# A change to a kernel

A Trainium2 kernel in raw Bass. Each change is traced through the code before it is run; then its result is given, and at the end why.

## The inputs

From the reference program:

~~~python
kernel_name = 'mk_adaln_d1_jaxref_r4_1d2b17'
_drawn_inputs = setup_inputs
def setup_inputs(seed: int=0):
    np.random.seed(seed)
    _w = jnp.asarray
    def _L0_attn_setup():
        import jax, jax.numpy as jnp
        import numpy as np
        HIDDEN = 1024
        HEAD_DIM = 128
        N_Q_HEADS = 32
        N_KV_HEADS = 8
        SLIDING_WINDOW = 256
        ROPE_THETA = 10000.0
        BATCH, SEQ = (1, 512)
        def _rope(t, pos):
            d = t.shape[-1]
            half = d // 2
            inv_freq = ROPE_THETA ** (-jnp.arange(half, dtype=jnp.float32) / half)
            ang = pos[:, None].astype(jnp.float32) * inv_freq[None, :]
            cos = jnp.cos(ang)[None, :, None, :]
            sin = jnp.sin(ang)[None, :, None, :]
            t1, t2 = (t[..., :half], t[..., half:])
            return jnp.concatenate([t1 * cos - t2 * sin, t1 * sin + t2 * cos], axis=-1)
        key = jax.random.key(seed)
        ks = jax.random.split(key, 5)
        w_scale = HIDDEN ** (-0.5)
        return {'x': jax.random.normal(ks[0], (BATCH, SEQ, HIDDEN), jnp.float32), 'wq': jax.random.normal(ks[1], (HIDDEN, N_Q_HEADS * HEAD_DIM), jnp.float32) * w_scale, 'wk': jax.random.normal(ks[2], (HIDDEN, N_KV_HEADS * HEAD_DIM), jnp.float32) * w_scale, 'wv': jax.random.normal(ks[3], (HIDDEN, N_KV_HEADS * HEAD_DIM), jnp.float32) * w_scale, 'wo': jax.random.normal(ks[4], (N_Q_HEADS * HEAD_DIM, HIDDEN), jnp.float32) * w_scale}
    _L0_attn_in = _L0_attn_setup()
    def _L0_ffn_setup():
        import jax, jax.numpy as jnp
        import numpy as np
        N_EXPERTS = 8
        TOP_K = 2
        D_MODEL = 1024
        RANK = 64
        key = jax.random.key(seed)
        k0, k1, k2, k3 = jax.random.split(key, 4)
        inputs = jax.random.normal(k0, (4, 512, D_MODEL), dtype=jnp.float32)
        gate_w = jax.random.normal(k1, (N_EXPERTS, D_MODEL), dtype=jnp.float32) * 0.02
        lora_A = jax.random.normal(k2, (N_EXPERTS, RANK, D_MODEL), dtype=jnp.float32) * 0.02
        lora_B = jax.random.normal(k3, (N_EXPERTS, D_MODEL, RANK), dtype=jnp.float32) * 0.02
        return {'inputs': inputs, 'gate_w': gate_w, 'lora_A': lora_A, 'lora_B': lora_B}
    _L0_ffn_in = _L0_ffn_setup()
    _L0_c = _w((lambda *s: np.random.randn(*s).astype(np.float32) * 0.05)(4, 1024))
    _L0_wmod = _w((lambda *s: np.random.randn(*s).astype(np.float32) * 0.05)(1024, 6 * 1024) * 1024 ** (-0.5))
    _d = {'L0_attn_x': _L0_attn_in['x'], 'L0_attn_wq': _L0_attn_in['wq'], 'L0_attn_wk': _L0_attn_in['wk'], 'L0_attn_wv': _L0_attn_in['wv'], 'L0_attn_wo': _L0_attn_in['wo'], 'L0_ffn_gate_w': _L0_ffn_in['gate_w'], 'L0_ffn_lora_A': _L0_ffn_in['lora_A'], 'L0_ffn_lora_B': _L0_ffn_in['lora_B'], 'L0_c': _L0_c, 'L0_wmod': _L0_wmod}
    _x0 = _d['L0_attn_x']
    _d['L0_attn_x'] = jax.random.normal(jax.random.fold_in(jax.random.key(seed), 1), (4, 512, 1024), dtype=_x0.dtype)
    del _x0
    return _d
def setup_inputs(seed=0):
    import zlib
    import numpy as np
    out = dict(_drawn_inputs(seed))
    spreads = {}
    factors = {'L0_ffn_gate_w': 3.524, 'L0_ffn_lora_A': 3.049, 'L0_ffn_lora_B': 3.055}
    for name, (base, spread) in spreads.items():
        noise = np.random.default_rng([zlib.crc32(name.encode()), seed]).standard_normal(out[name].shape)
        drawn = base * np.exp(spread * noise) if base else spread * noise
        out[name] = jnp.asarray(drawn.astype(out[name].dtype))
    for name, factor in factors.items():
        out[name] = (out[name] * factor).astype(out[name].dtype)
    return out
~~~

## The kernel

This version passes the check below. Parts that the changes do not touch are left out, as marked.

~~~python
from contextlib import ExitStack
import numpy as np
import concourse.bass as bass
from concourse import mybir
F32 = mybir.dt.float32
F32R = mybir.dt.float32r
U32 = mybir.dt.uint32
ALU = mybir.AluOpType
ACT = mybir.ActivationFunctionType
P = 128
BATCH, SEQ, D = 4, 512, 1024
HEADS, KV = 32, 8
GQ = HEADS // KV
HD = 128
WINDOW = 256
KT = D // P
QT = SEQ // P
UNITS = QT * GQ
SCALE = HD ** -0.5
EPS = 1e-5
E, R = 8, 64
ET = E * R // P
TILES = BATCH * QT
FAR = 3.0e38
NEG = -3.0e38
GROUPS = BATCH * KV
NC = 10
FAST_N = 256
LA = 3
LAG = 3
V_TURN = LA + 2
def key_tiles(i):
    return list(range(max(0, i - WINDOW // P), i + 1))
def constants():
# ... lines 35 to 42 left out
    return {
# ... lines 44 to 47 left out
        "iota": np.tile(np.arange(E, dtype=np.float32), (P, 1)),
    }
def adaln_block(nc, x, wq, wk, wv, wo, gate_w, lora_a, lora_b, c, wmod, cos, sin, mask, ident, iota, out):
    x_rows = x.rearrange("b s d -> (b s) d")
    out_rows = out.rearrange("b s d -> (b s) d")
    mod_d = nc.dram_tensor("mod_scratch", (6 * BATCH, D), F32, kind="Internal").ap()
    x1_d = nc.dram_tensor("x1_scratch", (BATCH * SEQ, D), F32, kind="Internal").ap()
    with ExitStack() as top:
        def sb(stack, name, shape, dt=F32):
            return stack.enter_context(nc.sbuf_tensor(name, shape, dt))
        def sem(name):
            return top.enter_context(nc.semaphore(name))
        bank = [top.enter_context(nc.psum_tensor(f"bank{i}", [P, 512], F32)) for i in range(8)]
        ident_t = sb(top, "ident_t", [P, P])
        modT = [sb(top, f"modT{l}", [P, BATCH, 2, KT]) for l in range(2)]
        modcur = sb(top, "modcur", [P, 1, 2, KT])
        barrier = sem("barrier")
        def plain(ins):
            return ins.wait_op(barrier, 5, "sem-ge")
        def phase_end(eng, k):
            eng.drain().then_inc(barrier, 1)
            eng.wait_ge(barrier, 5 * (k + 1))
        p0 = ExitStack()
        wm = [sb(p0, f"wm{i}", [P, KT, 512]) for i in range(2)]
        c_rows = sb(p0, "c_rows", [BATCH, D])
        c_sig = sb(p0, "c_sig", [BATCH, D])
        cT = sb(p0, "cT", [P, KT, BATCH])
        mrow = [sb(p0, f"mrow{i}", [BATCH, 512]) for i in range(2)]
        mabs = sb(p0, "mabs", [BATCH, 512])
        msgn = sb(p0, "msgn", [BATCH, 512])
        p0.close()
        NM = 6 * D // 512
        s_wm = [sem(f"s_wm{i}") for i in range(2)]
        s_c0 = sem("s_c0"); s_id = sem("s_id")
        s_sig = sem("s_sig"); s_v0 = sem("s_v0"); s_ct = sem("s_ct"); s_ctc = sem("s_ctc")
        s_mm0 = sem("s_mm0"); s_mr = sem("s_mr"); s_mt = sem("s_mt"); s_mc = sem("s_mc"); s_md = [sem("s_md0"), sem("s_md1")]
        def is_gate(j):
            return (j // 2) % 3 == 2
        def p0_sp(eng):
            eng.dma_start(ident_t[:], ident).then_inc(s_id, 16)
            eng.dma_start(c_rows[:], c).then_inc(s_c0, 16)
            for j in range(NM):
                if j >= 2:
                    eng.wait_ge(s_mm0, j - 1)
                eng.dma_start(wm[j % 2][:], wmod[:, j * 512:(j + 1) * 512].rearrange("(k p) n -> p k n", p=P)).then_inc(s_wm[j % 2], 16)
        def p0_act(eng):
            eng.wait_ge(s_c0, 16)
            eng.activation(c_sig[:], c_rows[:], ACT.Exp, scale=-1.0).then_inc(s_sig, 1)
            gates = 0
            for j in range(NM):
                eng.wait_ge(s_mm0, j + 1)
                if not is_gate(j):
                    if j >= 2 and not is_gate(j - 2):
                        eng.wait_ge(s_mt, sum(not is_gate(q) for q in range(j - 1)))
                    if j >= 2 and is_gate(j - 2):
                        eng.wait_ge(s_md[j % 2], 16 * sum(is_gate(q) for q in range(j % 2, j - 1, 2)))
                    eng.activation(mrow[j % 2][:], bank[j % 2][0:BATCH, :], ACT.Copy).then_inc(s_mr, 1)
                else:
                    eng.wait_ge(s_v0, v0_done[j])
                    q = j // 2 * BATCH
                    eng.dma_start(mod_d[q:q + BATCH, (j % 2) * 512:(j % 2 + 1) * 512], mrow[j % 2][:]).then_inc(s_md[j % 2], 16)
            for i in range(2):
                eng.wait_ge(s_md[i], 16 * sum(is_gate(q) for q in range(i, NM, 2)))
        v0_done, at = {}, 3
        for j in range(NM):
            at += 6 if is_gate(j) else 1
            v0_done[j] = at
        def p0_dve(eng):
            eng.wait_ge(s_sig, 1)
            eng.tensor_scalar(c_sig[:], c_sig[:], 1.0, None, ALU.add).then_inc(s_v0, 1)
            eng.wait_ge(s_v0, 1)
            eng.reciprocal(c_sig[:], c_sig[:]).then_inc(s_v0, 1)
            eng.wait_ge(s_v0, 2)
            eng.tensor_tensor(c_rows[:], c_rows[:], c_sig[:], ALU.mult).then_inc(s_v0, 1)
            eng.wait_ge(s_ct, 1)
            eng.tensor_copy(cT[:], bank[2][:, 0:KT * BATCH].rearrange("p (k b) -> p k b", b=BATCH)).then_inc(s_ctc, 1)
            turned = 0
            for j in range(NM):
                part, half = divmod(j, 2)
                if is_gate(j):
                    eng.wait_ge(s_mm0, j + 1)
                    if j >= 2 and not is_gate(j - 2):
                        eng.wait_ge(s_mt, turned)
                    v = v0_done[j] - 6
                    acc = bank[j % 2][0:BATCH, :]
                    steps = [
                        lambda: eng.tensor_scalar(mabs[:], acc, -1.0, None, ALU.mult),
                        lambda: eng.tensor_tensor(mabs[:], mabs[:], acc, ALU.max),
                        lambda: eng.tensor_scalar(mabs[:], mabs[:], 0.25, None, ALU.max),
                        lambda: eng.tensor_scalar(msgn[:], acc, 0.0, 2.0, ALU.is_ge, ALU.mult),
                        lambda: eng.tensor_scalar(msgn[:], msgn[:], -1.0, None, ALU.add),
                        lambda: eng.tensor_tensor(mrow[j % 2][:], msgn[:], mabs[:], ALU.mult),
                    ]
                    for n, step in enumerate(steps):
                        eng.wait_ge(s_v0, v + n)
                        step().then_inc(s_v0, 1)
                else:
                    turned += 1
                    eng.wait_ge(s_mt, turned)
                    src = bank[2 + turned % 2][:, 0:4 * BATCH].rearrange("p (k b) -> p b k", b=BATCH)
                    dst = modT[part // 3][:, :, part % 3, half * 4:half * 4 + 4]
                    eng.tensor_scalar(dst, src, float(part % 3), None, ALU.add).then_inc(s_v0, 1)
            eng.wait_ge(s_v0, v0_done[NM - 1])
        def p0_pe(eng):
            eng.wait_ge(s_id, 16)
            eng.wait_ge(s_v0, 3)
            for k in range(KT):
                m = eng.transpose(bank[2][:, k * BATCH:(k + 1) * BATCH], c_rows[:, k * P:(k + 1) * P], ident_t[0:BATCH, 0:BATCH])
            m.then_inc(s_ct, 1)
            eng.wait_ge(s_ctc, 1)
            turned = 0
            def turn(j):
                nonlocal turned
                if is_gate(j):
                    return
                turned += 1
                eng.wait_ge(s_mr, turned)
                if turned >= 3:
                    prev = [q for q in range(NM) if not is_gate(q)][turned - 3]
                    eng.wait_ge(s_v0, v0_done[prev])
                for k in range(4):
                    m = eng.transpose(bank[2 + turned % 2][:, k * BATCH:(k + 1) * BATCH], mrow[j % 2][:, k * P:(k + 1) * P],
                                      ident_t[0:BATCH, 0:BATCH])
                m.then_inc(s_mt, 1)
            for j in range(NM):
                eng.wait_ge(s_wm[j % 2], 16 * (j // 2 + 1))
                if j >= 2:
                    if is_gate(j - 2):
                        eng.wait_ge(s_v0, v0_done[j - 2])
                    else:
                        eng.wait_ge(s_mr, sum(not is_gate(q) for q in range(j - 1)))
                for k in range(KT):
                    m = eng.matmul(bank[j % 2][0:BATCH, :], cT[:, k, :], wm[j % 2][:, k, :], start=k == 0, stop=k == KT - 1)
                m.then_inc(s_mm0, 1)
                if j:
                    turn(j - 1)
            turn(NM - 1)
        p1 = ExitStack()
        def sl(pair, f):
            return tuple(f(t) for t in pair)
        def split_pair(stack, name, shape):
            return sb(stack, name + "_hi", shape, F32R), sb(stack, name + "_lo", shape, F32R)
        w_o = split_pair(p1, "w_o", [P, GQ, D])
        qo = split_pair(p1, "qo", [P, GQ, SEQ])
# ... lines 192 to 196 left out
        hT = split_pair(p1, "hT", [P, KT, SEQ])
# ... lines 198 to 200 left out
        rotated = [sb(p1, f"rotated{i}", [P, SEQ]) for i in range(2)]
# ... lines 202 to 214 left out
            xb = sb(a, "xb", [P, QT, D])
# ... lines 216 to 219 left out
        s_split = sem("s_split")
        s_proj = sem("s_proj")
        s_wo = sem("s_wo")
# ... lines 223 to 233 left out
        LN_STEPS = 3 * QT + 8
        s_wor = sem("s_wor")
# ... lines 236 to 247 left out
        def load_chunk(eng, slot, j, g):
            src, pat, kw = chunk_source(j, g)
            dst = stage[slot][:]
            if pat:
                dst = dst.rearrange(pat, **kw)
            eng.dma_start(dst, src).then_inc(s_stage[slot], 16)
        def p1_sp(eng):
            for t, src in ((cos_t, cos), (sin_t, sin), (mask_t, mask)):
                eng.dma_start(t[:], src).then_inc(s_cst, 16)
            load_chunk(eng, 0, 5, 0)
            with eng.Fori(0, GROUPS) as n:
                for j in range(NC):
                    eng.wait_ge(s_split, 10 * n + j + 1)
                    load_chunk(eng, (1 + j) % 2, j, (n + 1) % KV if j == 5 else n % KV)
        s_hi = sem("s_hi")
        def chunk(j):
            slot = (1 + j) % 2
# ... lines 265 to 276 left out
        def act_chunk(eng, n, j):
            slot, dst, src = chunk(j)
            if j == 0:
                eng.wait_ge(s_proj, 6 * n + 1)
            elif j == 5:
                eng.wait_ge(s_proj, 6 * n + 2)
            elif j == 6:
                eng.wait_ge(s_wo, 8 * n + 1)
            eng.wait_ge(s_stage[slot], 16 * (5 * n + (1 + j) // 2 + 1))
            eng.activation(dst[0], src, ACT.Copy).then_inc(s_hi, 1)
        def pool_chunk(eng, n, j):
            slot, dst, src = chunk(j)
            eng.wait_ge(s_hi, 10 * n + j + 2)
            eng.tensor_tensor(dst[1], src, dst[0].bitcast(F32), ALU.subtract).then_inc(s_split, 1)
        def first_chunk(eng, pool):
            slot, dst, src = chunk(5)
            if pool:
                eng.wait_ge(s_hi, 1)
                eng.tensor_tensor(dst[1], src, dst[0].bitcast(F32), ALU.subtract).then_inc(s_split, 1)
            else:
                eng.wait_ge(s_stage[slot], 16)
                eng.activation(dst[0], src, ACT.Copy).then_inc(s_hi, 1)
        def p1_pool(eng):
            eng.sem_inc(s_split, 1)
            first_chunk(eng, True)
            with eng.Fori(0, GROUPS) as n:
                for j in range(NC):
                    pool_chunk(eng, n, j)
        def mm3(eng, o, st, mv_, start, stop):
            eng.matmul(o, st[0], mv_[0], start=start, stop=False)
            eng.matmul(o, st[0], mv_[1], start=False, stop=False)
            return eng.matmul(o, st[1], mv_[0], start=False, stop=stop)
        def pe_project(eng, n, name, w, cols, bk, waits):
            bank_free(eng, n, name)
            for k in range(KT):
                if k in waits:
                    eng.wait_ge(*waits[k])
                m = mm3(eng, bank[bk][:], sl(w, lambda t: t[:, k, cols]), sl(hT, lambda t: t[:, k, :]), k == 0, k == KT - 1)
            m.then_inc(s_proj, 1)
        SBANK = [bank[2], bank[3], bank[4]]
        def pe_wo(eng, n, half):
            t, c = divmod(half, 2)
            if half == 0:
                eng.wait_ge(s_split, 10 * n + 12)
            if c == 0:
                eng.wait_ge(s_ol, QT * n + t + 1)
            if half >= 3:
                eng.wait_ge(s_wor, 8 * n + half - 1)
            for h in range(GQ):
                m = mm3(eng, SBANK[half % 3][:], sl(qo, lambda q: q[:, h, t * P:(t + 1) * P]),
                        sl(w_o, lambda w: w[:, h, c * 512:(c + 1) * 512]), h == 0, h == GQ - 1)
            m.then_inc(s_wo, 1)
        OBANK = [bank[7], bank[1]]
        def pe_scores(eng, n, u):
            i, h = divmod(u, GQ)
            kts = key_tiles(i)
            if i == 0:
                eng.wait_ge(s_qk, 5 * n + 2 + h)
            if u >= 3:
                eng.wait_ge(s_msk, UNITS * n + u - 2)
            cols = max(P * len(kts), FAST_N)
            mm3(eng, SBANK[u % 3][:, 0:cols], sl(qo, lambda q: q[:, h, i * P:(i + 1) * P]),
                sl(kt_, lambda k: k[:, kts[0] * P:kts[0] * P + cols]), True, True).then_inc(s_S, 1)
        def pe_turn(eng, n, u):
            eng.wait_ge(s_nrm[u % GQ], QT * n + u // GQ + 1)
# ... lines 342 to 346 left out
        def pe_values(eng, n, i):
            eng.wait_ge(s_ptl, UNITS * n + GQ * (i + 1))
            if i == 0:
                eng.wait_ge(s_v, n + 2)
            elif i >= 2:
                eng.wait_ge(s_ol, QT * n + i - 1)
# ... lines 353 to 356 left out
        K_AT = (1, 2, 3, 4, 5, 6, 13, 14)
        def pe_attention(eng, n, next_k):
            for u in range(UNITS):
                if u + LA < UNITS:
                    pe_scores(eng, n, u + LA)
                if next_k and u in K_AT:
                    k = K_AT.index(u)
                    if k == 0:
                        eng.wait_ge(s_split, 10 * n + 8)
                    m = mm3(eng, bank[0][:], sl(w_k, lambda t: t[:, k, :]), sl(hT, lambda t: t[:, k, :]), k == 0, k == KT - 1)
                    if k == KT - 1:
                        m.then_inc(s_proj, 1)
                pe_turn(eng, n, u)
                if u == 1:
                    eng.wait_ge(s_act, 7 * n + 6)
                    for t in range(QT):
                        m = eng.transpose(bank[7][:, t * P:(t + 1) * P], swapped[1][:, t * P:(t + 1) * P], ident_t[:])
                    m.then_inc(s_vt, 1)
                if u % GQ == 1 and GQ < u < UNITS - GQ:
                    pe_values(eng, n, u // GQ - 1)
            for i in (QT - 2, QT - 1):
                pe_values(eng, n, i)
        def pe_first_k(eng, n, b):
            eng.wait_ge(s_wor, 8 * n + 1)
            eng.wait_ge(s_split, 10 * n + 2)
            for k in range(KT):
                eng.wait_ge(s_h, KT * b + k + 1)
                m = mm3(eng, bank[0][:], sl(w_k, lambda t: t[:, k, :]), sl(hT, lambda t: t[:, k, :]), k == 0, k == KT - 1)
            m.then_inc(s_proj, 1)
        def pe_qv(eng, n):
            for h in range(GQ):
                waits = {2 * q: (s_split, 10 * n + 4 + q) for q in range(4)} if h == 0 else {}
                pe_project(eng, n, f"Q{h}", w_q, slice(h * HD, (h + 1) * HD), 1 - h % 2, waits)
            eng.wait_ge(s_wor, 8 * n + 1)
            for u in range(LA):
                pe_scores(eng, n, u)
            pe_project(eng, n, "V", w_v, slice(0, HD), 1, {})
        def pe_ln_turn(eng, b1):
            for k in range(KT):
                if k == 0:
                    eng.wait_ge(s_xn, QT * b1 + QT)
                if k >= 2:
                    eng.wait_ge(s_lna, KT * b1 + k - 1)
                for t in range(QT):
                    m = eng.transpose(bank[5 + k % 2][:, t * P:(t + 1) * P], xb[:, t, k * P:(k + 1) * P], ident_t[:])
                m.then_inc(s_lnT, 1)
        def p1_pe(eng):
            eng.sem_inc(s_proj, 1)
            eng.sem_inc(s_wo, 1)
            pe_ln_turn(eng, 0)
            with eng.Fori(0, BATCH) as b:
                pe_first_k(eng, KV * b, b)
                pe_qv(eng, KV * b)
                with eng.Fori(1, KV) as g:
                    n = b * KV + g
                    pe_attention(eng, n - 1, True)
                    for half in range(8):
                        pe_wo(eng, n - 1, half)
                    pe_qv(eng, n)
                n = b * KV + (KV - 1)
                pe_attention(eng, n, False)
                for half in range(6):
                    pe_wo(eng, n, half)
                pe_ln_turn(eng, b + 1)
                for half in range(6, 8):
                    pe_wo(eng, n, half)
        OUT_STEP = {GQ * i + GQ + 1 + LAG: i for i in range(QT - 2)}
        def act_rope(eng, n, r):
            slot = r % 2
            eng.wait_ge(s_dve, 5 * n + r + 1)
# ... lines 427 to 430 left out
            eng.activation(swapped[slot][0:half, :], bk[half:HD, :], ACT.Copy)
            eng.activation(swapped[slot][half:HD, :], bk[0:half, :], ACT.Copy).then_inc(s_act, 1)
            if r:
                act_chunk(eng, n, 5 + r)
            dst = kt_[0][:] if r == 0 else qo[0][:, r - 1, :]
            eng.wait_ge(s_ra, 5 * n + r + 1)
            eng.activation(dst, rotated[slot][:], ACT.Copy).then_inc(s_rh, 1)
        def act_project(eng, n):
            for j in (0, 1):
                act_chunk(eng, n, j)
            act_rope(eng, n, 0)
            for j in (2, 3, 4, 5):
                act_chunk(eng, n, j)
            for r in range(1, 1 + GQ):
                act_rope(eng, n, r)
        def act_attention(eng, n, b):
            for s in range(UNITS + LAG):
                if s == LA:
                    eng.wait_ge(s_proj, 6 * n + 7)
                    eng.wait_ge(s_qk, 5 * n + 4)
                    eng.activation(swapped[1][:], bank[1][:], ACT.Copy).then_inc(s_act, 1)
                if s == V_TURN:
                    eng.wait_ge(s_vt, n + 1)
                    eng.activation(v_[0][:], bank[7][:].rearrange("p (t d) -> p t d", d=HD), ACT.Copy).then_inc(s_act, 1)
                u = s - LAG
                if 0 <= u < UNITS:
                    i, h = divmod(u, GQ)
                    eng.wait_ge(s_T, UNITS * n + u + 1)
                    if h == 0 and i >= 2:
                        eng.wait_ge(s_pv, QT * n + i - 1)
                    if u == 0:
                        eng.wait_ge(s_x1, 16 * QT * b + 16)
                    nk = len(key_tiles(i))
                    eng.activation(pT[i % 2][0][:, 0:nk, h * P:(h + 1) * P],
                                   bank[5 + u % 2][:, 0:nk * P].rearrange("p (b q) -> p b q", q=P), ACT.Copy).then_inc(s_pth, 1)
                if s < UNITS:
                    w = P * len(key_tiles(s // GQ))
                    tile = prob[:, s % GQ, 0:w]
                    eng.wait_ge(s_msk, UNITS * n + s + 1)
                    eng.activation(tile, tile, ACT.Exp, bias=nbias[:, s:s + 1], scale=-1.0,
                                   accum_out=rowsum[:, s:s + 1]).then_inc(s_exp, 1)
                if s in OUT_STEP:
                    act_outputs(eng, n, OUT_STEP[s])
            for i in (QT - 2, QT - 1):
                act_outputs(eng, n, i)
        def act_outputs(eng, n, i):
            eng.wait_ge(s_pv, QT * n + i + 1)
            eng.activation(qo[0][:, :, i * P:(i + 1) * P], OBANK[i % 2][:].rearrange("p (h q) -> p h q", q=P), ACT.Copy).then_inc(s_oh, 1)
        def act_load_x(eng, b, tiles):
            for t in tiles:
                eng.dma_start(xb[:, t, :], x_rows[bass.ds(b * SEQ + t * P, P), :]).then_inc(s_xb[t], 16)
        def act_ln(eng, b1):
            eng.wait_ge(s_ln, LN_STEPS * b1 + LN_VAR)
            eng.activation(lnv[:, 1, :], lnv[:, 0, :], ACT.Sqrt).then_inc(s_sq, 1)
            for k in range(KT):
                eng.wait_ge(s_lnT, KT * b1 + k + 1)
                if k == 0:
                    eng.wait_ge(s_mc1, b1 + 1)
                if k >= 2:
                    eng.wait_ge(s_h, KT * b1 + k - 1)
                eng.activation(rotated[k % 2][:], bank[5 + k % 2][:], ACT.Identity, bias=modcur[:, 0, 0, k:k + 1],
                               scale=modcur[:, 0, 1, k:k + 1]).then_inc(s_lna, 1)
                eng.wait_ge(s_lna, KT * b1 + k + 1)
                eng.activation(hT[0][:, k, :], rotated[k % 2][:], ACT.Copy).then_inc(s_lnh, 1)
        def p1_act(eng):
            eng.sem_inc(s_x1, 16)
            act_load_x(eng, 0, range(QT))
            first_chunk(eng, False)
            act_ln(eng, 0)
            with eng.Fori(0, BATCH) as b:
                act_project(eng, KV * b)
                with eng.Fori(1, KV) as g:
                    n = b * KV + g
                    act_attention(eng, n - 1, b)
                    act_project(eng, n)
                n = b * KV + (KV - 1)
                act_attention(eng, n, b)
                act_load_x(eng, (b + 1) % BATCH, range(QT))
                eng.dma_start(ga_t[:], mod_d[bass.ds(2 * BATCH + b, 1), :].broadcast_to([P, D])).then_inc(s_ga, 16)
                act_ln(eng, b + 1)
                act_load_x(eng, b, range(QT))
                for t in range(QT):
                    eng.wait_ge(s_fin, 2 * QT * b + 2 * t + 2)
                    eng.dma_start(x1_d[bass.ds(b * SEQ + t * P, P), :], xb[:, t, :]).then_inc(s_x1, 16)
            eng.wait_ge(s_x1, 16 * TILES + 16)
        LN_VAR = 3 * QT + 1
        def dve_rope(eng, n, r):
            slot = r % 2
            bk = bank[0 if r % 2 == 0 else 1]
            eng.wait_ge(s_proj, 6 * n + 2 + r)
            eng.tensor_tensor(rotated[slot][:], bk[:], cos_t[:], ALU.mult).then_inc(s_dve, 1)
            eng.wait_ge(s_act, 7 * n + r + 1)
            eng.tensor_tensor(swapped[slot][:], swapped[slot][:], sin_t[:], ALU.mult).then_inc(s_rs, 1)
            eng.wait_ge(s_rs, 5 * n + r + 1)
            eng.wait_ge(s_dve, 5 * n + r + 1)
            eng.tensor_tensor(rotated[slot][:], rotated[slot][:], swapped[slot][:], ALU.add).then_inc(s_ra, 1)
            eng.wait_ge(s_rh, 5 * n + r + 1)
            eng.wait_ge(s_ra, 5 * n + r + 1)
            hi, lo = (kt_[0][:], kt_[1][:]) if r == 0 else (qo[0][:, r - 1, :], qo[1][:, r - 1, :])
            eng.tensor_tensor(lo, rotated[slot][:], hi.bitcast(F32), ALU.subtract).then_inc(s_qk, 1)
        def dve_wo(eng, n, half):
            t, cc = divmod(half, 2)
            eng.wait_ge(s_wo, 8 * n + half + 2)
            a = acc[:, t, cc * 512:(cc + 1) * 512]
            eng.tensor_tensor(a, SBANK[half % 3][:], a, ALU.add).then_inc(s_wor, 1)
        def dve_outputs(eng, n, i):
            eng.wait_ge(s_oh, QT * n + i + 1)
            o = OBANK[i % 2][:].rearrange("p (h q) -> p h q", q=P)
            eng.tensor_tensor(qo[1][:, :, i * P:(i + 1) * P], o, qo[0][:, :, i * P:(i + 1) * P].bitcast(F32),
                              ALU.subtract).then_inc(s_ol, 1)
        def dve_attention(eng, n):
            for s in range(UNITS + LAG):
# ... lines 543 to 550 left out
                if 0 <= u < UNITS:
# ... lines 552 to 555 left out
                    eng.tensor_tensor(lo, bank[5 + u % 2][:, 0:nk * P].rearrange("p (b q) -> p b q", q=P), hi.bitcast(F32),
                                      ALU.subtract).then_inc(s_ptl, 1)
                if 1 <= s < UNITS + 1:
                    eng.wait_ge(s_exp, UNITS * n + s)
                    eng.reciprocal(rrow[:, s - 1:s], rowsum[:, s - 1:s]).then_inc(s_rl, 1)
                    eng.wait_ge(s_rl, UNITS * n + s)
                    tile = prob[:, (s - 1) % GQ, 0:P * len(key_tiles((s - 1) // GQ))]
                    eng.tensor_scalar(tile, tile, rrow[:, s - 1:s], None, ALU.mult).then_inc(s_nrm[(s - 1) % GQ], 1)
                if s == V_TURN:
                    eng.wait_ge(s_act, 7 * n + 7)
                    eng.tensor_tensor(v_[1][:], bank[7][:].rearrange("p (t d) -> p t d", d=HD), v_[0][:].bitcast(F32),
                                      ALU.subtract).then_inc(s_v, 1)
                if s - 1 in OUT_STEP:
                    dve_outputs(eng, n, OUT_STEP[s - 1])
            for i in (QT - 2, QT - 1):
                dve_outputs(eng, n, i)
        def ln_ops(eng, xt, st, mv_, lv, steps, base, semaphore, ntile, wait_x, wait_sq, fill):
            cnt = [0]
            def do(ins):
                cnt[0] += 1
                ins.then_inc(semaphore, 1)
            def after():
                eng.wait_ge(semaphore, base + cnt[0])
            for t in range(ntile):
                wait_x(t)
                do(plain(eng.bn_stats(st[:, t, 0, :], xt(t)[:, 0:512])))
                do(eng.bn_stats(st[:, t, 1, :], xt(t)[:, 512:1024]))
                after()
                do(plain(eng.bn_aggr(mv_[:, t, :], st[:, t, :, :].rearrange("p a s -> p (a s)"))))
                fill(t)
            after()
            do(eng.tensor_scalar(lv[:, 0, :], mv_[:, :, 1], EPS, None, ALU.add))
            wait_sq()
            do(eng.reciprocal(lv[:, 1, :], lv[:, 1, :])); after()
            do(eng.tensor_tensor(lv[:, 2, :], lv[:, 1, :], lv[:, 1, :], ALU.mult)); after()
            do(eng.tensor_tensor(lv[:, 2, :], lv[:, 2, :], lv[:, 0, :], ALU.mult)); after()
            do(eng.tensor_scalar(lv[:, 2, :], lv[:, 2, :], -0.5, 1.5, ALU.mult, ALU.add)); after()
            do(eng.tensor_tensor(lv[:, 3, :], lv[:, 2, :], lv[:, 1, :], ALU.mult)); after()
            do(eng.tensor_scalar(lv[:, 4, :], mv_[:, :, 0], -1.0, None, ALU.mult)); after()
            do(eng.tensor_tensor(lv[:, 5, :], lv[:, 4, :], lv[:, 3, :], ALU.mult)); after()
            assert cnt[0] == steps, cnt
        def dve_ln(eng, b1, b, xloads, fill, fill2):
            eng.tensor_copy(modcur[:, 0, :, :], modT[0][:, bass.ds(b, 1), :, :].rearrange("p o s k -> p (o s) k")).then_inc(s_mc1, 1)
            ln_ops(eng, lambda t: xb[:, t, :], stats, mv, lnv, LN_STEPS, LN_STEPS * b1, s_ln, QT,
                   lambda t: eng.wait_ge(s_xb[t], 16 * xloads), lambda: eng.wait_ge(s_sq, b1 + 1), fill)
            for t in range(QT):
                eng.tensor_scalar(xb[:, t, :], xb[:, t, :], lnv[:, 3, t:t + 1], lnv[:, 5, t:t + 1], ALU.mult, ALU.add).then_inc(s_xn, 1)
            fill2()
            for k in range(KT):
                eng.wait_ge(s_lnh, KT * b1 + k + 1)
                eng.tensor_tensor(hT[1][:, k, :], rotated[k % 2][:], hT[0][:, k, :].bitcast(F32), ALU.subtract).then_inc(s_h, 1)
        def p1_dve(eng):
            eng.sem_inc(s_v, 1)
            eng.sem_inc(s_wor, 1)
            eng.memset(acc[:], 0.0).then_inc(s_acc0, 1)
            eng.wait_ge(s_cst, 48)
            dve_ln(eng, 0, 0, 1, lambda t: None, lambda: None)
            with eng.Fori(0, BATCH) as b:
                for r in range(1 + GQ):
                    dve_rope(eng, KV * b, r)
                with eng.Fori(1, KV) as g:
                    n = b * KV + g
                    dve_attention(eng, n - 1)
                    eng.wait_ge(s_acc0, b + 1)
                    dve_wo(eng, n - 1, 0)
                    dve_rope(eng, n, 0)
                    for half in range(1, 8):
                        dve_wo(eng, n - 1, half)
                    for r in range(1, 1 + GQ):
                        dve_rope(eng, n, r)
                n = b * KV + (KV - 1)
                dve_attention(eng, n)
                def fill2():
                    dve_wo(eng, n, 4)
                    dve_wo(eng, n, 5)
                dve_ln(eng, b + 1, (b + 1) % BATCH, 2 * b + 2, lambda t: dve_wo(eng, n, t), fill2)
                dve_wo(eng, n, 6)
                dve_wo(eng, n, 7)
                eng.wait_ge(s_ga, 16 * b + 16)
                eng.wait_ge(s_wor, 8 * n + 9)
                for t in range(QT):
                    eng.tensor_tensor(acc[:, t, :], acc[:, t, :], ga_t[:], ALU.mult).then_inc(s_fin, 1)
                    eng.wait_ge(s_fin, 2 * QT * b + 2 * t + 1)
                    eng.wait_ge(s_xb[t], 16 * (2 * b + 3))
                    eng.tensor_tensor(xb[:, t, :], xb[:, t, :], acc[:, t, :], ALU.add).then_inc(s_fin, 1)
                eng.wait_ge(s_fin, 2 * QT * b + 2 * QT)
                eng.memset(acc[:], 0.0).then_inc(s_acc0, 1)
        p2 = ExitStack()
        SLOTS = 4
        def tile_slot(buf, t):
            return buf[:, bass.ds(t % SLOTS, 1), :].rearrange("p o d -> p (o d)")
# ... lines 647 to 681 left out
        NTURN = KT + 2 * ET + 1
        LN2_STEPS = 3 + 8
        GATE = 9
# ... lines 685 to 692 left out
        def p2_sp(eng):
            eng.wait_ge(s_proj, 6 * GROUPS + 1)
            eng.dma_start(a_in[:], lora_a.rearrange("(c e) r d -> (e r) c d", e=2)).then_inc(t_in, 16)
            for e in range(E):
                eng.dma_start(b_in[:, :, e, :], lora_b[e].rearrange("(k p) r -> p k r", p=P)).then_inc(t_in, 16)
            eng.dma_start(g_in[:], gate_w).then_inc(t_in, 16)
            eng.dma_start(iota_t[:], iota).then_inc(t_in, 16)
        def p2_sp_tiles(eng):
            eng.sem_inc(t_out, 16)
            for t in range(3):
                if t == 2:
                    eng.wait_ge(t_x1[0], 16)
                    eng.wait_ge(t_gb[0], 16)
                p2_load(eng, t, t % 2)
            def body(t, slot, ld):
                eng.wait_ge(t_x1[slot], 16 * ld)
                eng.wait_ge(t_gb[slot], 16 * ld)
                p2_load(eng, t + 2, slot)
                p2_store(eng, t - 1)
            tile_pairs(eng, body)
            for t in (TILES - 2, TILES - 1):
                p2_store(eng, t)
            for s in (t_x1[0], t_gb[0]):
                eng.wait_ge(s, 16 * (TILES // 2 + 1))
            eng.wait_ge(t_out, 16 * TILES + 16)
        T_IN = 16 * (3 + E)
        def p2_load(eng, t, slot):
            eng.dma_start(tile_slot(x1, t), x1_d[bass.ds(t % TILES * P, P), :]).then_inc(t_x1[slot], 16)
            eng.dma_start(tile_slot(gb, t), mod_d[bass.ds(5 * BATCH + t % TILES // QT, 1), :].broadcast_to([P, D])).then_inc(t_gb[slot], 16)
# ... lines 722 to 725 left out
        def p2_act_ln(eng, t, slot):
            eng.wait_ge(t_ln, LN2_STEPS * t + 4)
            eng.activation(lnv2[:, 1, :], lnv2[:, 0, :], ACT.Sqrt).then_inc(t_sq, 1)
# ... lines 729 to 751 left out
        def p2_act(eng):
            for n, (src, dst, w) in enumerate(turned_weights()):
                eng.wait_ge(t_T, n + 1)
                eng.activation(dst[0], bank[n % 2][:, 0:w * len(src)], ACT.Copy).then_inc(t_hi, 1)
            p2_act_ln(eng, 0, 0)
            p2_act_h(eng, 0, 0)
            p2_act_ln(eng, 1, 1)
            p2_act_mid(eng, 0)
            p2_act_h(eng, 1, 1)
            p2_act_u(eng, 0)
            def body(t, slot, ld):
                p2_act_ln(eng, t + 1, 1 - slot)
                p2_act_mid(eng, t)
                p2_act_h(eng, t + 1, 1 - slot)
                p2_act_u(eng, t)
            tile_pairs(eng, body)
            t = TILES - 1
            p2_act_mid(eng, t)
            p2_act_u(eng, t)
# ... lines 771 to 784 left out
            def do(ins):
                cnt[0] += 1
                ins.then_inc(t_gate, 1)
                eng.wait_ge(t_gate, base + cnt[0])
# ... lines 789 to 827 left out
        def p2_pool(eng):
            p2_pool_h(eng, 0, 0)
            p2_pool_h(eng, 1, 1)
            def body(t, slot, ld):
                p2_pool_h(eng, t + 1, 1 - slot)
                p2_pool_y(eng, t - 1, 1 - slot, ld if slot == 1 else ld - 1)
            tile_pairs(eng, body)
            p2_pool_y(eng, TILES - 2, 0, TILES // 2)
            p2_pool_y(eng, TILES - 1, 1, TILES // 2)
        def p2_dve(eng):
            for n, (src, dst, w) in enumerate(turned_weights()):
                eng.wait_ge(t_hi, n + 1)
                eng.tensor_tensor(dst[1], bank[n % 2][:, 0:w * len(src)], dst[0].bitcast(F32), ALU.subtract).then_inc(t_lo, 1)
            eng.wait_ge(t_in, T_IN)
            p2_dve_ln(eng, 0, 0, 1)
            p2_dve_ln(eng, 1, 1, 1)
            p2_dve_gate(eng, 0)
            p2_dve_u(eng, 0)
            def body(t, slot, ld):
                p2_dve_ln(eng, t + 1, 1 - slot, ld + (1 if slot == 1 else 0))
                p2_dve_gate(eng, t)
                p2_dve_y(eng, t - 1, 1 - slot, ld if slot == 1 else ld - 1)
                p2_dve_u(eng, t)
            tile_pairs(eng, body)
            t = TILES - 1
            p2_dve_gate(eng, t)
            p2_dve_y(eng, t - 1, 0, TILES // 2)
            p2_dve_u(eng, t)
            p2_dve_y(eng, t, 1, TILES // 2)
        def p2_pe(eng):
# ... lines 858 to 865 left out
            def turn(t):
                eng.wait_ge(t_xn, t + 1)
                if not (isinstance(t, int) and t == 0):
                    eng.wait_ge(t_aff, 2 * t)
                for half in range(2):
                    for k in range(4 * half, 4 * half + 4):
                        m = eng.transpose(bank[6 + half][:, (k % 4) * P:(k % 4 + 1) * P], xn2[:, k * P:(k + 1) * P], ident_t[:])
                    m.then_inc(t_hT, 1)
            def up(t, slot):
# ... lines 875 to 881 left out
                for k in range(KT):
                    if k == KT // 2:
                        eng.wait_ge(t_lg, t + 1)
                        plain(eng.transpose(bank[3][:, 0:E], lgT[:], ident_t[0:E, 0:E])).then_inc(t_GT, 1)
                    m = mm3(eng, bank[2][:], sl(h2[slot], lambda h: h[:, k, :]), sl(aT, lambda a: a[:, k, :]), k == 0, k == KT - 1)
                m.then_inc(t_U, 1)
# ... lines 888 to 912 left out
            down(TILES - 2)
            turn_u(TILES - 1)
            down(TILES - 1)
        block = top.enter_context(nc.Block())
        @block.sync
        def _(eng):
            p0_sp(eng); phase_end(eng, 0)
            p1_sp(eng)
            for i, s in enumerate(s_stage):
                eng.wait_ge(s, 16 * (5 * GROUPS + 1 - i))
            p2_sp(eng)
            phase_end(eng, 1)
            p2_sp_tiles(eng)
        @block.gpsimd
        def _(eng):
            phase_end(eng, 0)
            p1_pool(eng); phase_end(eng, 1)
            p2_pool(eng)
        @block.scalar
        def _(eng):
            p0_act(eng); phase_end(eng, 0)
            p1_act(eng); phase_end(eng, 1)
            p2_act(eng)
        @block.vector
        def _(eng):
            p0_dve(eng); phase_end(eng, 0)
            p1_dve(eng); phase_end(eng, 1)
            for s, credit in ((t_h2, 1), (t_us, 1), (t_ul, 1), (t_UT, 1), (t_y, 2)):
                eng.sem_inc(s, credit)
            p2_dve(eng)
        @block.tensor
        def _(eng):
            p0_pe(eng); phase_end(eng, 0)
            p1_pe(eng); phase_end(eng, 1)
            p2_pe(eng)
_INS = {"L0_attn_x": "x", "L0_attn_wq": "wq", "L0_attn_wk": "wk", "L0_attn_wv": "wv", "L0_attn_wo": "wo",
        "L0_ffn_gate_w": "gate_w", "L0_ffn_lora_A": "lora_a", "L0_ffn_lora_B": "lora_b", "L0_c": "c", "L0_wmod": "wmod"}
def kernel(**inputs):
    from concourse import bacc
    from concourse.bass_utils import run_bass_kernel_spmd
# ... lines 953 to 955 left out
    for name, a in given.items():
        arrays[f"in_{name}"] = a
        args[name] = nc.dram_tensor(f"in_{name}", a.shape, mybir.dt.from_np(a.dtype), kind="ExternalInput").ap()
    args["out"] = nc.dram_tensor("out", (BATCH, SEQ, D), F32, kind="ExternalOutput").ap()
# ... lines 960 to 963 left out
~~~

## The check

Each version is built for the chip and then run in the instruction-level simulator with its race detector on. The run must end, and the outputs must be finite and agree with the reference within bounds. A version can fail by a data race, a semaphore race, a deadlock, NaN or inf, wrong values, a read of memory that it has not written, or a refusal by the build. The simulator fills memory that was never written with NaN and refuses most reads of bytes that still belong to an earlier tile.

## Change 1, to the kernel above

~~~diff
--- before.py
+++ after.py
@@ -62,11 +62,12 @@
         modT = [sb(top, f"modT{l}", [P, BATCH, 2, KT]) for l in range(2)]
         modcur = sb(top, "modcur", [P, 1, 2, KT])
         barrier = sem("barrier")
+        s_id = sem("s_id")
         def plain(ins):
-            return ins.wait_op(barrier, 5, "sem-ge")
-        def phase_end(eng, k):
+            return ins.wait_op(s_id, 16, "sem-ge")
+        def attention_end(eng):
             eng.drain().then_inc(barrier, 1)
-            eng.wait_ge(barrier, 5 * (k + 1))
+            eng.wait_ge(barrier, 5)
         p0 = ExitStack()
         wm = [sb(p0, f"wm{i}", [P, KT, 512]) for i in range(2)]
         c_rows = sb(p0, "c_rows", [BATCH, D])
@@ -77,8 +78,9 @@
         msgn = sb(p0, "msgn", [BATCH, 512])
         p0.close()
         NM = 6 * D // 512
+        LN_AT = NM - KT
         s_wm = [sem(f"s_wm{i}") for i in range(2)]
-        s_c0 = sem("s_c0"); s_id = sem("s_id")
+        s_c0 = sem("s_c0")
         s_sig = sem("s_sig"); s_v0 = sem("s_v0"); s_ct = sem("s_ct"); s_ctc = sem("s_ctc")
         s_mm0 = sem("s_mm0"); s_mr = sem("s_mr"); s_mt = sem("s_mt"); s_mc = sem("s_mc"); s_md = [sem("s_md0"), sem("s_md1")]
         def is_gate(j):
@@ -87,13 +89,15 @@
             eng.dma_start(ident_t[:], ident).then_inc(s_id, 16)
             eng.dma_start(c_rows[:], c).then_inc(s_c0, 16)
             for j in range(NM):
+                if j == 2:
+                    first_loads(eng)
                 if j >= 2:
                     eng.wait_ge(s_mm0, j - 1)
                 eng.dma_start(wm[j % 2][:], wmod[:, j * 512:(j + 1) * 512].rearrange("(k p) n -> p k n", p=P)).then_inc(s_wm[j % 2], 16)
         def p0_act(eng):
             eng.wait_ge(s_c0, 16)
             eng.activation(c_sig[:], c_rows[:], ACT.Exp, scale=-1.0).then_inc(s_sig, 1)
-            gates = 0
+            first_chunk(eng, False)
             for j in range(NM):
                 eng.wait_ge(s_mm0, j + 1)
                 if not is_gate(j):
@@ -106,8 +110,10 @@
                     eng.wait_ge(s_v0, v0_done[j])
                     q = j // 2 * BATCH
                     eng.dma_start(mod_d[q:q + BATCH, (j % 2) * 512:(j % 2 + 1) * 512], mrow[j % 2][:]).then_inc(s_md[j % 2], 16)
-            for i in range(2):
-                eng.wait_ge(s_md[i], 16 * sum(is_gate(q) for q in range(i, NM, 2)))
+                if j == 3:
+                    act_ln_sqrt(eng, 0)
+                if j >= LN_AT:
+                    act_ln_chunk(eng, 0, j - LN_AT)
         v0_done, at = {}, 3
         for j in range(NM):
             at += 6 if is_gate(j) else 1
@@ -123,6 +129,10 @@
             eng.tensor_copy(cT[:], bank[2][:, 0:KT * BATCH].rearrange("p (k b) -> p k b", b=BATCH)).then_inc(s_ctc, 1)
             turned = 0
             for j in range(NM):
+                if j == 3:
+                    dve_ln_stats(eng, 0, 1, lambda t: None)
+                if j == LN_AT:
+                    dve_ln_normalise(eng, 0)
                 part, half = divmod(j, 2)
                 if is_gate(j):
                     eng.wait_ge(s_mm0, j + 1)
@@ -147,6 +157,11 @@
                     src = bank[2 + turned % 2][:, 0:4 * BATCH].rearrange("p (k b) -> p b k", b=BATCH)
                     dst = modT[part // 3][:, :, part % 3, half * 4:half * 4 + 4]
                     eng.tensor_scalar(dst, src, float(part % 3), None, ALU.add).then_inc(s_v0, 1)
+                if j == 3:
+                    eng.wait_ge(s_v0, v0_done[3])
+                    dve_ln_mod(eng, 0)
+                if j >= LN_AT:
+                    dve_ln_chunk(eng, 0, j - LN_AT)
             eng.wait_ge(s_v0, v0_done[NM - 1])
         def p0_pe(eng):
             eng.wait_ge(s_id, 16)
@@ -181,6 +196,8 @@
                 m.then_inc(s_mm0, 1)
                 if j:
                     turn(j - 1)
+                if j >= LN_AT:
+                    pe_ln_chunk(eng, 0, j - LN_AT)
             turn(NM - 1)
         p1 = ExitStack()
         def sl(pair, f):
@@ -251,10 +268,11 @@
             if pat:
                 dst = dst.rearrange(pat, **kw)
             eng.dma_start(dst, src).then_inc(s_stage[slot], 16)
-        def p1_sp(eng):
+        def first_loads(eng):
             for t, src in ((cos_t, cos), (sin_t, sin), (mask_t, mask)):
                 eng.dma_start(t[:], src).then_inc(s_cst, 16)
             load_chunk(eng, 0, 5, 0)
+        def p1_sp(eng):
             with eng.Fori(0, GROUPS) as n:
                 for j in range(NC):
                     eng.wait_ge(s_split, 10 * n + j + 1)
@@ -297,7 +315,6 @@
                 eng.wait_ge(s_stage[slot], 16)
                 eng.activation(dst[0], src, ACT.Copy).then_inc(s_hi, 1)
         def p1_pool(eng):
-            eng.sem_inc(s_split, 1)
             first_chunk(eng, True)
             with eng.Fori(0, GROUPS) as n:
                 for j in range(NC):
@@ -391,19 +408,15 @@
             for u in range(LA):
                 pe_scores(eng, n, u)
             pe_project(eng, n, "V", w_v, slice(0, HD), 1, {})
-        def pe_ln_turn(eng, b1):
-            for k in range(KT):
-                if k == 0:
-                    eng.wait_ge(s_xn, QT * b1 + QT)
-                if k >= 2:
-                    eng.wait_ge(s_lna, KT * b1 + k - 1)
-                for t in range(QT):
-                    m = eng.transpose(bank[5 + k % 2][:, t * P:(t + 1) * P], xb[:, t, k * P:(k + 1) * P], ident_t[:])
-                m.then_inc(s_lnT, 1)
+        def pe_ln_chunk(eng, b1, k):
+            if k == 0:
+                eng.wait_ge(s_xn, QT * b1 + QT)
+            if k >= 2:
+                eng.wait_ge(s_lna, KT * b1 + k - 1)
+            for t in range(QT):
+                m = eng.transpose(bank[5 + k % 2][:, t * P:(t + 1) * P], xb[:, t, k * P:(k + 1) * P], ident_t[:])
+            m.then_inc(s_lnT, 1)
         def p1_pe(eng):
-            eng.sem_inc(s_proj, 1)
-            eng.sem_inc(s_wo, 1)
-            pe_ln_turn(eng, 0)
             with eng.Fori(0, BATCH) as b:
                 pe_first_k(eng, KV * b, b)
                 pe_qv(eng, KV * b)
@@ -417,7 +430,8 @@
                 pe_attention(eng, n, False)
                 for half in range(6):
                     pe_wo(eng, n, half)
-                pe_ln_turn(eng, b + 1)
+                for k in range(KT):
+                    pe_ln_chunk(eng, b + 1, k)
                 for half in range(6, 8):
                     pe_wo(eng, n, half)
         OUT_STEP = {GQ * i + GQ + 1 + LAG: i for i in range(QT - 2)}
@@ -479,24 +493,20 @@
         def act_load_x(eng, b, tiles):
             for t in tiles:
                 eng.dma_start(xb[:, t, :], x_rows[bass.ds(b * SEQ + t * P, P), :]).then_inc(s_xb[t], 16)
-        def act_ln(eng, b1):
+        def act_ln_sqrt(eng, b1):
             eng.wait_ge(s_ln, LN_STEPS * b1 + LN_VAR)
             eng.activation(lnv[:, 1, :], lnv[:, 0, :], ACT.Sqrt).then_inc(s_sq, 1)
-            for k in range(KT):
-                eng.wait_ge(s_lnT, KT * b1 + k + 1)
-                if k == 0:
-                    eng.wait_ge(s_mc1, b1 + 1)
-                if k >= 2:
-                    eng.wait_ge(s_h, KT * b1 + k - 1)
-                eng.activation(rotated[k % 2][:], bank[5 + k % 2][:], ACT.Identity, bias=modcur[:, 0, 0, k:k + 1],
-                               scale=modcur[:, 0, 1, k:k + 1]).then_inc(s_lna, 1)
-                eng.wait_ge(s_lna, KT * b1 + k + 1)
-                eng.activation(hT[0][:, k, :], rotated[k % 2][:], ACT.Copy).then_inc(s_lnh, 1)
+        def act_ln_chunk(eng, b1, k):
+            eng.wait_ge(s_lnT, KT * b1 + k + 1)
+            if k == 0:
+                eng.wait_ge(s_mc1, b1 + 1)
+            if k >= 2:
+                eng.wait_ge(s_h, KT * b1 + k - 1)
+            eng.activation(rotated[k % 2][:], bank[5 + k % 2][:], ACT.Identity, bias=modcur[:, 0, 0, k:k + 1],
+                           scale=modcur[:, 0, 1, k:k + 1]).then_inc(s_lna, 1)
+            eng.wait_ge(s_lna, KT * b1 + k + 1)
+            eng.activation(hT[0][:, k, :], rotated[k % 2][:], ACT.Copy).then_inc(s_lnh, 1)
         def p1_act(eng):
-            eng.sem_inc(s_x1, 16)
-            act_load_x(eng, 0, range(QT))
-            first_chunk(eng, False)
-            act_ln(eng, 0)
             with eng.Fori(0, BATCH) as b:
                 act_project(eng, KV * b)
                 with eng.Fori(1, KV) as g:
@@ -506,8 +516,12 @@
                 n = b * KV + (KV - 1)
                 act_attention(eng, n, b)
                 act_load_x(eng, (b + 1) % BATCH, range(QT))
+                for i in range(2):
+                    eng.wait_ge(s_md[i], 16 * sum(is_gate(q) for q in range(i, NM, 2)))
                 eng.dma_start(ga_t[:], mod_d[bass.ds(2 * BATCH + b, 1), :].broadcast_to([P, D])).then_inc(s_ga, 16)
-                act_ln(eng, b + 1)
+                act_ln_sqrt(eng, b + 1)
+                for k in range(KT):
+                    act_ln_chunk(eng, b + 1, k)
                 act_load_x(eng, b, range(QT))
                 for t in range(QT):
                     eng.wait_ge(s_fin, 2 * QT * b + 2 * t + 2)
@@ -594,22 +608,20 @@
             do(eng.tensor_scalar(lv[:, 4, :], mv_[:, :, 0], -1.0, None, ALU.mult)); after()
             do(eng.tensor_tensor(lv[:, 5, :], lv[:, 4, :], lv[:, 3, :], ALU.mult)); after()
             assert cnt[0] == steps, cnt
-        def dve_ln(eng, b1, b, xloads, fill, fill2):
+        def dve_ln_mod(eng, b):
             eng.tensor_copy(modcur[:, 0, :, :], modT[0][:, bass.ds(b, 1), :, :].rearrange("p o s k -> p (o s) k")).then_inc(s_mc1, 1)
+        def dve_ln_stats(eng, b1, xloads, fill):
             ln_ops(eng, lambda t: xb[:, t, :], stats, mv, lnv, LN_STEPS, LN_STEPS * b1, s_ln, QT,
                    lambda t: eng.wait_ge(s_xb[t], 16 * xloads), lambda: eng.wait_ge(s_sq, b1 + 1), fill)
+        def dve_ln_normalise(eng, b1):
             for t in range(QT):
                 eng.tensor_scalar(xb[:, t, :], xb[:, t, :], lnv[:, 3, t:t + 1], lnv[:, 5, t:t + 1], ALU.mult, ALU.add).then_inc(s_xn, 1)
-            fill2()
-            for k in range(KT):
-                eng.wait_ge(s_lnh, KT * b1 + k + 1)
-                eng.tensor_tensor(hT[1][:, k, :], rotated[k % 2][:], hT[0][:, k, :].bitcast(F32), ALU.subtract).then_inc(s_h, 1)
+        def dve_ln_chunk(eng, b1, k):
+            eng.wait_ge(s_lnh, KT * b1 + k + 1)
+            eng.tensor_tensor(hT[1][:, k, :], rotated[k % 2][:], hT[0][:, k, :].bitcast(F32), ALU.subtract).then_inc(s_h, 1)
         def p1_dve(eng):
-            eng.sem_inc(s_v, 1)
-            eng.sem_inc(s_wor, 1)
             eng.memset(acc[:], 0.0).then_inc(s_acc0, 1)
             eng.wait_ge(s_cst, 48)
-            dve_ln(eng, 0, 0, 1, lambda t: None, lambda: None)
             with eng.Fori(0, BATCH) as b:
                 for r in range(1 + GQ):
                     dve_rope(eng, KV * b, r)
@@ -625,10 +637,13 @@
                         dve_rope(eng, n, r)
                 n = b * KV + (KV - 1)
                 dve_attention(eng, n)
-                def fill2():
-                    dve_wo(eng, n, 4)
-                    dve_wo(eng, n, 5)
-                dve_ln(eng, b + 1, (b + 1) % BATCH, 2 * b + 2, lambda t: dve_wo(eng, n, t), fill2)
+                dve_ln_mod(eng, (b + 1) % BATCH)
+                dve_ln_stats(eng, b + 1, 2 * b + 2, lambda t: dve_wo(eng, n, t))
+                dve_ln_normalise(eng, b + 1)
+                dve_wo(eng, n, 4)
+                dve_wo(eng, n, 5)
+                for k in range(KT):
+                    dve_ln_chunk(eng, b + 1, k)
                 dve_wo(eng, n, 6)
                 dve_wo(eng, n, 7)
                 eng.wait_ge(s_ga, 16 * b + 16)
@@ -916,34 +931,40 @@
         block = top.enter_context(nc.Block())
         @block.sync
         def _(eng):
-            p0_sp(eng); phase_end(eng, 0)
+            p0_sp(eng)
             p1_sp(eng)
             for i, s in enumerate(s_stage):
                 eng.wait_ge(s, 16 * (5 * GROUPS + 1 - i))
             p2_sp(eng)
-            phase_end(eng, 1)
+            attention_end(eng)
             p2_sp_tiles(eng)
         @block.gpsimd
         def _(eng):
-            phase_end(eng, 0)
-            p1_pool(eng); phase_end(eng, 1)
+            eng.sem_inc(s_split, 1)
+            p1_pool(eng); attention_end(eng)
             p2_pool(eng)
         @block.scalar
         def _(eng):
-            p0_act(eng); phase_end(eng, 0)
-            p1_act(eng); phase_end(eng, 1)
+            eng.sem_inc(s_x1, 16)
+            act_load_x(eng, 0, range(QT))
+            p0_act(eng)
+            p1_act(eng); attention_end(eng)
             p2_act(eng)
         @block.vector
         def _(eng):
-            p0_dve(eng); phase_end(eng, 0)
-            p1_dve(eng); phase_end(eng, 1)
+            eng.sem_inc(s_v, 1)
+            eng.sem_inc(s_wor, 1)
+            p0_dve(eng)
+            p1_dve(eng); attention_end(eng)
             for s, credit in ((t_h2, 1), (t_us, 1), (t_ul, 1), (t_UT, 1), (t_y, 2)):
                 eng.sem_inc(s, credit)
             p2_dve(eng)
         @block.tensor
         def _(eng):
-            p0_pe(eng); phase_end(eng, 0)
-            p1_pe(eng); phase_end(eng, 1)
+            eng.sem_inc(s_proj, 1)
+            eng.sem_inc(s_wo, 1)
+            p0_pe(eng)
+            p1_pe(eng); attention_end(eng)
             p2_pe(eng)
 _INS = {"L0_attn_x": "x", "L0_attn_wq": "wq", "L0_attn_wk": "wk", "L0_attn_wv": "wv", "L0_attn_wo": "wo",
         "L0_ffn_gate_w": "gate_w", "L0_ffn_lora_A": "lora_a", "L0_ffn_lora_B": "lora_b", "L0_c": "c", "L0_wmod": "wmod"}
~~~

### Trace

1. The diff, hunk by hunk.
- `s_id` is created earlier. `plain` now waits on `s_id`, and `phase_end` becomes `attention_end` (one barrier, at 5).
- `LN_AT = NM - KT` is added: NM=12, KT=8, so 4.
- `p0_sp` issues `first_loads` at j=2 (cos, sin, mask, stage slot 0).
- `p0_act` runs `first_chunk`, `act_ln_sqrt` at j=3 and `act_ln_chunk` for j>=4. Its closing waits on `s_md` go.
- `p0_dve` gets the layer-norm statistics, normalise, mod copy and chunks.
- `p0_pe` gets `pe_ln_chunk` (banks 5 and 6, `s_lnT`).
- `p1_sp` loses its first loads, `p1_pool` its credit, and `p1_pe`, `p1_act` and `p1_dve` lose their first-batch layer norm and credits. `pe_ln_turn`, `act_ln` and `dve_ln` are split up.
- `p1_act` waits on `s_md` before the `ga_t` load.
- The engine blocks lose the barrier between phases 0 and 1. Credits and the `xb` load move to their head.

2. Does the new interleaving deadlock? `is_gate` holds for j = 4, 5, 10, 11.
- DVE at j=3 runs the statistics and waits for `s_sq`. ACT gives it after its own j=3, which needs `s_mm0`>=4 and `s_mt`>=2. PE's j=3 matmuls need `s_mr`>=2, and turn(1) follows the j=2 matmuls. None of these needs DVE's j=3.
- DVE then waits `s_mt`>=4. PE does turn(3) after the j=4 matmuls and before `pe_ln_chunk(0)`, which waits `s_xn`>=4 from DVE's normalise at j=4. The order is consistent.
- DVE's chunk 0 waits `s_lnh`>=1. ACT gets there after `v0_done[4]`, which DVE raised just before, and after `s_lnT`>=1 and `s_mc1`>=1.
- Middle trip j=6: PE waits `v0_done[4]`, and `pe_ln_chunk(2)` waits `s_lna`>=1. ACT waits `s_md[0]`>=16, then `s_lnT`>=3 and `s_h`>=1. All are earlier events.
- Last trip j=11: `pe_ln_chunk(7)` waits `s_lna`>=6, from ACT's j=9.
No cycle appears.

3. Are the layer-norm operands there? `xb` is loaded at ACT's head and statistics wait `s_xb[t]`>=16. `modcur` is copied after `s_v0`>=`v0_done[3]`, when parts 0 and 1 of `modT[0]` are written (j=0..3), and ACT waits `s_mc1`. `plain` now waits on `s_id`>=16, a value never lowered in the printed lines. `hT` lo is produced before `s_h`. That closes.

4. Banks 0 and 1 across the old barrier: what now keeps phase 1 off them? Within phase 0 the release of a bank read by gate j is the wait at j+2: `if is_gate(j - 2): eng.wait_ge(s_v0, v0_done[j - 2])`. For j=10 and 11 the trip j+2 does not exist, and the barrier did that work.
- Gate 10 is in `bank[0][0:4]`. DVE reads it after `s_mm0`>=11 through `acc` in three steps: the negation, the max and the `is_ge`.
- PE after the j=10 matmuls: turn(9), `pe_ln_chunk(6)` (`s_lna`>=5), then j=11, which waits `s_wm[1]`>=96 and `v0_done[9]`, writes bank 1, does turn(10) (returns at once) and `pe_ln_chunk(7)` (`s_lna`>=6, ACT's chunk 5 at j=9). turn(11) returns at once.
- Next is `pe_first_k(eng, 0, 0)`. `s_wor`>=1 is the credit at the head of DVE's block. `s_split`>=2 is the credit plus the Pool's `first_chunk`, which needs only `s_hi`>=1. `s_h`>=1 at k=0 is DVE's chunk 0, run at j=4. Then `mm3(eng, bank[0][:], ..., k == 0, ...)` overwrites bank 0, partitions 0-3 included.

5. Does one of those waits carry DVE's j=10 reads indirectly? `s_wm[1]` for j=11 follows an SP load gated by `s_mm0`>=10, that is j=9's matmuls. `v0_done[9]` precedes gate 10 in DVE's order. `s_lna`>=6 comes from ACT's j=9, before ACT waits `v0_done[10]`. `s_h` reaches 7, after gate 10, only at k=6 of `pe_first_k`, six chunks after the overwrite. Hence the PE write of bank 0 and DVE's reads of gate 10 are unordered. They are also two engines on one bank and quadrant, which the Trainium skill's PSUM page lists as a collision that the hardware does not arbitrate.

6. Bank 1 with gate 11: `pe_qv` follows `pe_first_k`, whose k=7 waits `s_h`>=8, DVE's chunk 7, issued after gate 11's steps. DVE waits `s_v0` between those steps, and chunk 7 waits `s_lnh`>=8, which ACT raises after `s_v0`>=`v0_done[11]`. So gate 11 is finished and bank 1 is covered, whatever `bank_free` holds.

7. SBUF: `p0.close()` comes before `p1`, and no printed allocation stands between, so `w_o` starts where `wm[0]` did. Bytes per partition in phase 0: `wm` 32768, `c_rows` 4096 and `c_sig` 4096 (to 40960), `cT` 128, `mrow` 4096 (41088 to 45184), `mabs` 2048, `msgn` 2048 (to 49280). Phase 1: `w_o` 32768, `qo` hi to 40960, `qo` lo to 49152. The last 128 bytes of `msgn` meet the first tensor of left-out lines 192-196; not decided here.
- `w_o` over `wm`: ACT writes it after its own wait `s_mm0`>=12, and the Pool's write follows through `s_hi`. Covered.
- `qo[1]` over `mrow`: DVE's `dve_rope(0, 1)` writes `qo[1][:, 0, :]`, bytes 40960 to 43008, over `mrow[0]`. Gate 10's `dma_start(mod_d..., mrow[j % 2][:])` reads `mrow[0]`, and its completion is counted only by `s_md[0]`. That is waited at j=6 for 16 (gate 4), and for 32 only before the `ga_t` load, after all eight groups of batch 0. ACT's later increments show issue, not the DMA's end. Gate 11 and `mrow[1]` against h=0 and h=1 are alike. A second unordered pair.

8. Weighing. Both findings are missing orders, not values: the bank 0 overwrite (step 5) comes first, the `mrow` DMA read against the `qo` write (step 7) after it. The deadlock walk found nothing. The likeliest result is that the race detector reports a data race on PSUM bank 0 between the PE's first K projection and DVE's gate reads.

Verdict before the run: it fails with a data race (chance of passing: 4 in 100).

### Result

The version failed with a data race.

~~~text
PsumBankConflict: PSUM bank conflict (core 0): PE WRITE(bank0) and the earlier DVE READ(bank0) both use PSUM bank 0, partitions 0-31, and nothing orders them: the earlier instruction is DVE instruction #57 and engine PE is only synchronized with DVE instructions through #51.
Prior Instruction I-1453 : DVE TensorTensor wait:S[s_v0]>=24 out=[dt.float32@mabs_set:[[512, 4], [1, 512]]] in=[dt.float32@mabs_set:[[512, 4], [1, 512]], dt.float32@bank0_set:[[512, 4], [1, 512]]] op=AluOpType.max  update:S[s_v0]++1
Current Instruction I-3016 :  PE Matmult wait:S[s_h]>=R[PE_tmp_3013] out=[dt.float32@bank0_set:[[512, 128], [1, 512]]] in=[dt.float32r@hT_hi_set:[[4096, 128], [1, 512]], dt.float32r@w_k_hi_set:[[1024, 128], [1, 128]]] start_tensor_calc=True stop_tensor_calc=False tile_size=(128, 128) tile_position=(0, 0) 
~~~

## Trying a fix

Steps 4 and 5 found this: gate 10's max waits `s_v0`>=24, whereas PE knows only `v0_done[9]`=23 before K projection reuses `bank[0]`. PE needs `v0_done[10]`=29 first. Step 7's `mrow` reads need both `s_md` counts before ACT's phase-1 increments, on which the `qo` writes depend.

~~~diff
--- before.py
+++ after.py
@@ -200,4 +200,5 @@
                     pe_ln_chunk(eng, 0, j - LN_AT)
             turn(NM - 1)
+            eng.wait_ge(s_v0, v0_done[NM - 2])
         p1 = ExitStack()
         def sl(pair, f):
@@ -508,4 +509,6 @@
             eng.activation(hT[0][:, k, :], rotated[k % 2][:], ACT.Copy).then_inc(s_lnh, 1)
         def p1_act(eng):
+            for i in range(2):
+                eng.wait_ge(s_md[i], 16 * sum(is_gate(q) for q in range(i, NM, 2)))
             with eng.Fori(0, BATCH) as b:
                 act_project(eng, KV * b)
@@ -517,6 +520,4 @@
                 act_attention(eng, n, b)
                 act_load_x(eng, (b + 1) % BATCH, range(QT))
-                for i in range(2):
-                    eng.wait_ge(s_md[i], 16 * sum(is_gate(q) for q in range(i, NM, 2)))
                 eng.dma_start(ga_t[:], mod_d[bass.ds(2 * BATCH + b, 1), :].broadcast_to([P, D])).then_inc(s_ga, 16)
                 act_ln_sqrt(eng, b + 1)
~~~

Gate 10 finishes before PE leaves phase 0, and needs nothing PE issues later, so no cycle forms. Gate 11 stays covered by `s_h`>=8 before bank 1 is reused. ACT waits for 32 on each `s_md`; its later `s_rh` carries that order to DVE's `qo[1]` writes. `ga_t` still follows those waits. The main remaining risk is the 128-byte tail of `msgn` under a left-out tensor, or another overlap there. Passing is likely. Chance of passing: 86 in 100.

The patched version passed the check.

The run confirms the two waits together; it was not made on a chip. The PE wait cures the bank 0 fault. The `s_md` waits, moved ahead of ACT's phase 1, were not tested alone. What is given up is overlap of the first K projection with gate 10, and of `act_project` with the last gate stores. The cause's "PE knows only `v0_done[9]`=23" is false: turn(9) waits `v0_done[7]`=21.

## Why change 1 failed

The deciding rule is in the Trainium skill's PSUM page: a TensorE write and a VectorE access on one bank and quadrant are not arbitrated. Before the change `phase_end(eng, 0)` held the PE until DVE had finished every gate, so the last gates needed no release two trips later. A chip could collide or compute wrong gates (not run).

The trace in hindsight. The forecast before the run, a data race on bank 0, was right. Steps 4 and 5 decided it: the bank, the two engines and the early `s_h` count hold.

Step 4 is false where j=11 "waits `s_wm[1]`>=96 and `v0_done[9]`". For j - 2 = 9, part 9 // 2 = 4 is no gate, so the second wait is `s_mr`>=8. Step 5 repeats `v0_done[9]`. Neither changes the finding, since ACT raises `s_mr` to 8 at its j=9, which does not wait for gate 10.

Step 7's second fault, `mrow` read by DMA against the `qo` write, rests on an assumed allocator layout and was not reported. Step 7 is also false where it sets `mrow[1]` against h=0 and h=1: by its own byte counts `mrow[1]` is 43136 to 45184, which meets `qo[1]` at h=1 (43008 to 45056) and h=2 (from 45056). In the first kernel `p0_act`'s closing `s_md` waits and the barrier closed it. The patched version lacks it: ACT waits on both `s_md` at the head of `p1_act`, before `act_project`.

To carry over. When a barrier between two phases is removed, list the last trips whose buffer was released by a wait two trips later, and find for each PSUM bank, and for each SBUF buffer whose bytes the next phase reuses, which wait now orders its last access, a DMA's read included, before the next phase's first write.
